# A change to a kernel

A Trainium2 kernel in raw Bass. Each change is traced through the code before it is run; then its result is given, and at the end why.

## The inputs

The reference program's inputs, by name, type and shape:

~~~text
x: float32 [3125, 128]
src: int32 [100000]
dst: int32 [100000]
edge_type_4: int32 [100000]
edge_weight: float32 [100000]
L0_gnn_W1w: float32 [128, 128]
L0_gnn_W1b: float32 [128]
L0_gnn_U1w: float32 [128, 128]
L0_gnn_U1b: float32 [128]
L0_gnn_W2w: float32 [128, 128]
L0_gnn_W2b: float32 [128]
L0_gnn_U2w: float32 [128, 128]
L0_gnn_U2b: float32 [128]
L0_gnn_W3w: float32 [128, 128]
L0_gnn_W3b: float32 [128]
L0_gnn_U3w: float32 [128, 128]
L0_gnn_U3b: float32 [128]
L0_gnn_bn_g: float32 [128]
L0_gnn_bn_b: float32 [128]
L0_gnn_m_w0: float32 [128, 128]
L0_gnn_m_b0: float32 [128]
L0_gnn_m_bng: float32 [128]
L0_gnn_m_bnb: float32 [128]
L0_gnn_m_w1: float32 [128, 128]
L0_gnn_m_b1: float32 [128]
L1_gnn_W: float32 [4, 128, 128]
L1_gnn_attn_src: float32 [4, 4, 32]
L1_gnn_attn_dst: float32 [4, 4, 32]
L1_gnn_bias: float32 [128]
L1_gnn_ln_gamma: float32 [128]
L1_gnn_ln_beta: float32 [128]
L2_gnn_q_w: float32 [128, 128]
L2_gnn_q_b: float32 [128]
L2_gnn_k_w: float32 [128, 128]
L2_gnn_v_w: float32 [128, 128]
L2_gnn_out_w: float32 [128, 128]
L2_gnn_out_b: float32 [128]
L2_gnn_g1: float32 [128]
L2_gnn_b1: float32 [128]
L2_gnn_lin1_w: float32 [512, 128]
L2_gnn_lin1_b: float32 [512]
L2_gnn_lin2_w: float32 [128, 512]
L2_gnn_lin2_b: float32 [128]
L2_gnn_g2: float32 [128]
L2_gnn_b2: float32 [128]
L3_gnn_Wm: float32 [257, 128]
L3_gnn_bm: float32 [128]
L3_gnn_W1: float32 [256, 128]
L3_gnn_b1: float32 [128]
L3_gnn_W2: float32 [128, 128]
L3_gnn_b2: float32 [128]
~~~

## The kernel

This version passes the check below. Parts that the changes do not touch are left out, as marked.

~~~python
from contextlib import ExitStack, contextmanager
import concourse.bass as bass
from concourse import mybir
F32 = mybir.dt.float32
F16 = mybir.dt.float16
BF16 = mybir.dt.bfloat16
I32 = mybir.dt.int32
ALU = mybir.AluOpType
ACT = mybir.ActivationFunctionType
AX = mybir.AxisListType
P = 128
N, D, E = 3125, 128, 100000
# ... lines 13 to 15 left out
HALF = 14
BODY = 2 * HALF
# ... lines 18 to 40 left out
FOUND = 4
BATCH = FOUND * P
# ... lines 43 to 51 left out
HS = D + H1
ARENA = 35040
BIG = 1e30
# ... lines 55 to 73 left out
    eng.nop(nofuse=True)
# ... lines 75 to 85 left out
def allocate(nc, ctx):
# ... lines 87 to 118 left out
    m.edge_w = sb("edge_w", [P, D])
# ... lines 120 to 123 left out
    m.psum = ctx.enter_context(nc.psum_tensor("psum", [P, 8, 512], F32))
# ... lines 125 to 156 left out
def setup_phase(nc, m, I):
    with phase(nc, "setup_phase") as sem:
        A = Arena(m)
# ... lines 160 to 204 left out
        ps = m.psum
        WGROUPS = SLOTS // 4
        (S_DSTF, S_LOI, S_HII, S_LO, S_HI, S_PREV) = range(1, 7)
        with nc.Block() as block:
            @block.gpsimd
            def _(eng):
# ... lines 211 to 236 left out
                eng.memset(neutral[:, R1 - RH:R1 + D], -BIG).then_inc(const, 1)
# ... lines 238 to 269 left out
            def _(eng):
# ... lines 271 to 286 left out
                eng.dma_start(m.edge_w[:, :], I["L3_gnn_Wm"][2 * D, :].partition_broadcast(P)).then_inc(l_small, 16)
# ... lines 288 to 345 left out
            def _(eng):
# ... lines 347 to 399 left out
                step(eng.tensor_scalar(m.reset[:, :], m.keep[:, :], -1.0, BIG, ALU.add, ALU.mult))
# ... lines 401 to 413 left out
                for r in range(REL):
                    step(eng.tensor_scalar(m.other_rel[:, :, r], typf, float(r), -BIG, ALU.not_equal, ALU.mult))
# ... lines 416 to 418 left out
                step(eng.tensor_scalar(m.whole_neg[:, :], ps[:, 5, 0:P], -1.0, BIG, ALU.add, ALU.mult))
# ... lines 420 to 432 left out
def layer0_edges(nc, m, I):
    with phase(nc, "layer0_edges") as sem:
        A = Arena(m)
# ... lines 436 to 452 left out
        ps = m.psum
# ... lines 454 to 457 left out
        carried = sem("x_carried")
# ... lines 459 to 467 left out
        summed = sem("rows_summed")
# ... lines 469 to 476 left out
        with nc.Block() as block:
            @block.sync
            def _(eng):
# ... lines 480 to 486 left out
                with eng.Fori(0, TURNS - 1) as i:
                    hold(eng, carried, i * BODY + 2)
# ... lines 489 to 492 left out
                    hold(eng, carried, i * BODY + HALF + 2)
# ... lines 494 to 497 left out
                hold(eng, carried, (TURNS - 1) * BODY + 2)
# ... lines 499 to 526 left out
            def _(eng):
# ... lines 528 to 533 left out
                eng.engine_nop().then_inc(carried, 1)
# ... lines 535 to 559 left out
                def group(i, g, started):
# ... lines 561 to 563 left out
                    for s in grouped(g) + [placed(g)]:
                        j = s % HALF
                        prev = xr[h][:, j - 1, :] if j else xr[1 - h][:, HALF - 1, :]
                        eng.wait_ge(carried, i * BODY + s + 1)
                        eng.scalar_tensor_tensor(out=xr[h][:, j, :], in0=prev, scalar=keeps[:, s:s + 1], in1=xr[h][:, j, :],
                                                 op0=ALU.mult, op1=ALU.add).then_inc(carried, 1)
                    eng.wait_ge(keys_in[h], 16 * i + 16)
                    eng.wait_ge(summed, i * GROUPS + g + 1)
# ... lines 572 to 584 left out
                def turn(i, started):
                    eng.wait_ge(carried, i * BODY + 1)
# ... lines 587 to 612 left out
            def _(eng):
# ... lines 614 to 616 left out
                eng.nop().then_inc(summed, DEEP)
# ... lines 618 to 627 left out
                def turn(i, started):
                    for g in range(GROUPS):
# ... lines 630 to 634 left out
                        t.then_inc(summed, 1)
# ... lines 636 to 643 left out
            def _(eng):
# ... lines 645 to 647 left out
                def keep_rows(i, v):
                    i, v = (i - 1, v + GROUPS) if v < 0 else (i, v)
                    k = len(grouped(v))
                    eng.wait_ge(summed, i * GROUPS + v + 1 + DEEP)
# ... lines 652 to 656 left out
                def turn(i, started):
# ... lines 658 to 660 left out
                    for g in range(GROUPS):
                        h, q = g // PER_HALF, g // 2
                        eng.wait_ge(summed, i * GROUPS + g + 1)
                        for k, s in enumerate(grouped(g)):
                            eng.wait_ge(carried, i * BODY + s + 2)
                            eng.activation(xv[g % DEEP][:, k, 0:D], xr[h][:, s % HALF, :], ACT.Copy, scale=vals[:, s:s + 1]).then_inc(weighed, 1)
                        s = placed(g)
                        eng.wait_ge(carried, i * BODY + s + 2)
                        if g % 2 == 0:
                            eng.wait_ge(put, i * PLACED + g + 2)
                        eng.activation(xp[q][:, g % 2, :], xr[h][:, s % HALF, :], ACT.Copy, scale=vals[:, s:s + 1]).then_inc(weighed, 1)
# ... lines 672 to 685 left out
    def __init__(self, eng, sem, start=0):
        self.eng, self.sem, self.n = eng, sem, start
# ... lines 688 to 702 left out
def layer0_nodes(nc, m, I):
    with phase(nc, "layer0_nodes") as sem:
        A = Arena(m)
# ... lines 706 to 713 left out
        sd_b, scale, shift = A(1), A(1), A(1)
# ... lines 715 to 722 left out
        ps = m.psum
# ... lines 724 to 755 left out
        with nc.Block() as block:
# ... lines 757 to 845 left out
            def _(eng):
# ... lines 847 to 864 left out
                for k, (at, n) in enumerate(CHUNKS):
                    eng.activation(hT[:, at:at + n], oT[:, at:at + n], ACT.Relu, bias=shift, scale=scale).then_inc(h_made, 1)
# ... lines 867 to 872 left out
                for k, (at, n) in enumerate(CHUNKS):
                    eng.activation(h2T[:, at:at + n], gT[:, at:at + n], ACT.Relu, bias=shift, scale=scale).then_inc(h2_made, 1)
# ... lines 875 to 890 left out
            def _(eng):
# ... lines 892 to 913 left out
                def norm(var, root, scaled, g, b):
# ... lines 915 to 918 left out
                    v.then(eng.tensor_tensor(scale, sd_b, c(g), ALU.mult))
                    v.then(eng.tensor_tensor(sd_b, mv_b[:, 0:1], scale, ALU.mult))
# ... lines 921 to 965 left out
        self.before = before
# ... lines 967 to 970 left out
def maxima_step(eng, step, resets, e, fwd, top, gap):
# ... lines 972 to 976 left out
    if step == 1:
        return eng.tensor_tensor_scan(flat(fwd), resets[:, 0:n], flat(e), -BIG, ALU.add, ALU.max)
    if step == 2:
        return eng.tensor_tensor_scan(flat(top)[:, ::-1], resets[:, 1:n + 1][:, ::-1], flat(fwd)[:, ::-1], -BIG, ALU.add, ALU.max)
    return eng.scalar_tensor_tensor(out=gap, in0=top, scalar=FLOOR, in1=e, op0=ALU.max, op1=ALU.subtract)
# ... lines 982 to 987 left out
def layer1_edges(nc, m, I):
    with phase(nc, "layer1_edges") as sem:
        A = Arena(m)
# ... lines 991 to 995 left out
        feat = [A(HALF, HS) for _ in range(RING - 1)]
        W = HALF * HS
        feat.append(m.xT[:, 0:W].rearrange("p (t f) -> p t f", f=HS))
# ... lines 999 to 1015 left out
        scored, weighed, summed = sem("score_steps"), sem("weight_steps"), sem("sum_steps")
# ... lines 1017 to 1035 left out
        with nc.Block() as block:
            @block.sync
            def _(eng):
                for c in range(2):
                    eng.dma_start(ed_all[:, c * T // 2:(c + 1) * T // 2, :], lanes(m.seg_dst)[:, c * T // 2:(c + 1) * T // 2, :]).then_inc(ed_in[c], 16)
                with eng.Fori(0, LOOPS) as i:
                    for k in range(RING):
                        hold(eng, summed, sums_before(i, k) + SUMS1)
# ... lines 1044 to 1048 left out
            def _(eng):
                eng.indirect_dma_start(out=ed_first, out_offset=None, in_=m.dst1,
                                       in_offset=bass.IndirectOffsetOnAxis(ap=m.lane_first[:, 0:1], axis=0)).then_inc(ed_first_in, 16)
                with eng.Fori(0, LOOPS) as i:
                    for k in range(RING):
# ... lines 1054 to 1056 left out
                        for j in range(HALF):
                            eng.indirect_dma_start(out=feat[k][:, j, :], out_offset=None, in_=m.table1,
                                                   in_offset=bass.IndirectOffsetOnAxis(ap=idx[k][:, j:j + 1], axis=0)).then_inc(landed[k], 16)
            @block.scalar
            def _(eng):
# ... lines 1062 to 1078 left out
                def exponentials(i, k):
# ... lines 1080 to 1084 left out
                    eng.activation(ex[k % 2], gap[k % 2], ACT.Exp, scale=-1.0).then_inc(exped, 1)
                    stage_resets(*half(i, k + 2))
                def set_apart(i, k, ts):
                    for t in ts:
                        eng.wait_ge(summed, sums_before(i, k) - SUMS1 + OLD1 + t + 1)
                        for r in range(REL - (t < BY_DVE)):
                            eng.activation(apart[:, t, r * D:(r + 1) * D], feat[k][:, t, 0:D], ACT.Copy, scale=hot[k % 2][:, t, r:r + 1]).then_inc(masked, 1)
                def turn(i, last):
                    for k in range(RING):
# ... lines 1094 to 1099 left out
                        hold(eng, summed, sums_before(i, k))
# ... lines 1101 to 1107 left out
                eng.wait_ge(summed, sums_before(LOOPS, 0))
                fill(RING - 1)
            @block.vector
            def _(eng):
                f = Steps(eng, begun)
                for h in range(2):
                    f.put(eng.memset(resets[h], -BIG))
                    f.put(eng.memset(all_keeps[h], 0.0))
                    f.put(eng.memset(sums[h], 0.0))
                f.put(eng.memset(fwd, -BIG))
                f.put(eng.memset(top[RING - 1], -BIG))
# ... lines 1119 to 1121 left out
                eng.engine_nop().then_inc(summed, SUMS1)
# ... lines 1123 to 1137 left out
                def score(i, k, step):
                    now = e[:, :, 1:COLS]
                    eng.wait_ge(scored, SCORES1 * nth(i, k) + step + 1)
                    if step == 0:
                        eng.wait_ge(landed[k], 16 * HALF * (i + 1))
                        eng.wait_ge(marks, nth(i, k) + 1)
                        ins = eng.tensor_tensor(score4, feat[k][:, :, D:HS], ed[:, edges(i, k), :], ALU.add)
# ... lines 1145 to 1152 left out
                def weigh(i, k, step):
# ... lines 1154 to 1156 left out
                    elif step > 1:
                        eng.wait_ge(weighed, weighed_before(i, k) + step)
                        eng.wait_ge(hot_made, nth(i, k) + 1)
                        eng.tensor_tensor(apart[:, 0:BY_DVE, (REL - 1) * D:], feat[k][:, 0:BY_DVE, 0:D],
                                          hot[k % 2][:, 0:BY_DVE, REL - 1:REL].broadcast_to([P, BY_DVE, D]), ALU.mult).then_inc(weighed, 1)
                    else:
                        eng.wait_ge(weighed, weighed_before(i, k) + 1)
                        by_head = feat[k][:, :, 0:D].rearrange("p t (a d) -> p t a d", d=D1)
                        eng.tensor_tensor(by_head, by_head, spread(weight, 3, [P, HALF, H1, D1]), ALU.mult).then_inc(weighed, 1)
                def add_up(i, k, weighs=True, scores=True):
                    v = LoopSteps(eng, summed, sums_before(i, k))
# ... lines 1168 to 1205 left out
def carry_sums(nc, m, states, chunks, heads):
    with phase(nc, f"carry_sums_{heads}") as sem:
        A = Arena(m)
# ... lines 1209 to 1213 left out
        add = [A(2, P) for _ in range(C)]
# ... lines 1215 to 1218 left out
        ps = m.psum
# ... lines 1220 to 1228 left out
        with nc.Block() as block:
# ... lines 1230 to 1257 left out
            def _(eng):
                v = Steps(eng, vec)
                end = m.lane_end
                for c in range(C):
# ... lines 1262 to 1266 left out
                    v.put(eng.memset(run[c][:, 2, 0:1], -BIG))
                    v.wait()
                    eng.engine_nop().then_inc(wide_made, 1)
                for c in range(C):
                    eng.wait_ge(turned, c + 1)
                    v.then(eng.tensor_tensor_scan(run[c][:, 2, 1:P + 1], m.whole_neg[:, :], ps[:, c, 2 * P:3 * P], -BIG, ALU.add, ALU.max))
# ... lines 1273 to 1310 left out
def layer1_nodes(nc, m, I):
    with phase(nc, "layer1_nodes") as sem:
        A = Arena(m)
# ... lines 1314 to 1323 left out
        ps = m.psum
# ... lines 1325 to 1341 left out
        with nc.Block() as block:
# ... lines 1343 to 1413 left out
            def _(eng):
                v = Steps(eng, vec)
                scale = float(D2) ** -0.5
                v.put(eng.tensor_tensor(kept_in, m.xN[:, :, :], spread(r("L1_gnn_bias"), 1, [P, NB, D]), ALU.add))
                v.put(eng.tensor_tensor(shifted, m.xN[:, :, :], spread(r("L1_gnn_ln_beta"), 1, [P, NB, D]), ALU.add))
                v.put(eng.tensor_scalar(q_bias, r("L2_gnn_q_b"), scale, None, ALU.mult))
# ... lines 1420 to 1465 left out
                def queries(k):
                    b0, b1 = blocks(k)
                    eng.wait_ge(qkv_sum, k + 1)
                    eng.scalar_tensor_tensor(out=q2[:, b0:b1, :], in0=ps[:, 2 + k % 2, 0:CHUNKS[k][1]].rearrange("p (b f) -> p b f", f=D), scalar=scale,
# ... lines 1470 to 1474 left out
def layer2_edges(nc, m, I):
    with phase(nc, "layer2_edges") as sem:
        A = Arena(m)
# ... lines 1478 to 1493 left out
        carried = sem("queries_carried")
        scored, summed = sem("score_steps"), sem("sum_steps")
# ... lines 1496 to 1509 left out
        with nc.Block() as block:
            @block.sync
            def _(eng):
                def load(i, k):
                    eng.dma_start(q[k % RING], lanes(m.seg_rows)[:, edges(i, k), :]).then_inc(q_in[k % RING], 16)
                def turn(i, last):
                    for k in range(RING):
                        hold(eng, carried, carried_before(i, k) + 1)
                        if k == 0 or not last:
                            load(i, k + RING - 1)
                        hold(eng, summed, sums_before(i, k) + SUMS2)
# ... lines 1521 to 1540 left out
            def _(eng):
# ... lines 1542 to 1550 left out
                with eng.Fori(0, LOOPS) as i:
                    for k in range(RING):
# ... lines 1553 to 1556 left out
                        eng.activation(ex[h], gap[h], ACT.Exp, scale=-1.0).then_inc(exped, 1)
                        stage_marks(k, edges(i, k + 2))
                        hold(eng, summed, sums_before(i, k) - SUMS2 + OLD2)
# ... lines 1560 to 1565 left out
            def _(eng):
                f = Steps(eng, begun)
                for h in range(2):
                    f.put(eng.memset(resets[h], -BIG))
                f.put(eng.memset(fwd, -BIG))
                f.put(eng.memset(rows[1][:, HALF - 1, 0:MAX], 0.0))
                f.put(eng.memset(rows[1][:, HALF - 1, MAX:R2], -BIG))
# ... lines 1573 to 1576 left out
                eng.engine_nop().then_inc(carried, 1)
                eng.engine_nop().then_inc(scored, 1)
                eng.engine_nop().then_inc(summed, SUMS2)
# ... lines 1580 to 1582 left out
                def carry(i, k, j):
# ... lines 1584 to 1586 left out
                    eng.wait_ge(carried, carried_before(i, k) + j)
                    eng.scalar_tensor_tensor(out=q[k][:, j, :], in0=q[k][:, j - 1, :] if j else q[k - 1][:, HALF - 1, :],
                                             scalar=carry_keeps[k % 2][:, j:j + 1], in1=q[k][:, j, :], op0=ALU.mult, op1=ALU.add).then_inc(carried, 1)
                def score(i, k, step):
                    eng.wait_ge(scored, scores_before(i, k) + step)
                    if step == 0:
                        eng.wait_ge(landed[k], 16 * HALF * (i + 1))
                        eng.wait_ge(carried, carried_before(i, k) + HALF)
# ... lines 1595 to 1600 left out
                def add_up(i, k, scores=True, carries=True):
                    v = LoopSteps(eng, summed, sums_before(i, k))
# ... lines 1603 to 1636 left out
def layer2_nodes(nc, m, I):
    with phase(nc, "layer2_nodes") as sem:
        A = Arena(m)
# ... lines 1640 to 1652 left out
        sd_b, scale, shift = A(1), A(1), A(1)
# ... lines 1654 to 1656 left out
        ps = m.psum
# ... lines 1658 to 1678 left out
        with nc.Block() as block:
# ... lines 1680 to 1756 left out
            def _(eng):
# ... lines 1758 to 1769 left out
                for k, (at, n) in enumerate(CHUNKS):
                    eng.activation(bT[:, at:at + n], sT[:, at:at + n], ACT.Identity, bias=shift, scale=scale).then_inc(b_made, 1)
# ... lines 1772 to 1780 left out
                for k, (at, n) in enumerate(CHUNKS):
                    eng.activation(sT[:, at:at + n], sT[:, at:at + n], ACT.Identity, bias=shift, scale=scale).then_inc(b2_made, 1)
# ... lines 1783 to 1798 left out
            def _(eng):
# ... lines 1800 to 1809 left out
                    eng.wait_ge(state_in[k], 16 * (b1 - b0))
                    t = top[:, b0:b1, :]
                    v.then(eng.tensor_tensor(t, own[:, b0:b1, :], st[:, b0:b1, MAX:R2], ALU.max))
                    v.put(eng.tensor_tensor(ex4[:, 0, b0:b1, :], st[:, b0:b1, MAX:R2], t, ALU.subtract))
                    v.then(eng.tensor_tensor(ex4[:, 1, b0:b1, :], own[:, b0:b1, :], t, ALU.subtract))
                    eng.engine_nop().then_inc(expo, 1)
                def values(k):
                    b0, b1 = blocks(k)
                    d, a, own_values = den[:, b0:b1, :], aN[:, b0:b1, :], kvn[:, b0:b1, D:2 * D]
                    eng.wait_ge(exped, k + 1)
                    v.then(eng.tensor_tensor(d, st[:, b0:b1, SUM:MAX], ex4[:, 0, b0:b1, :], ALU.mult))
                    v.then(eng.tensor_tensor(d, d, ex4[:, 1, b0:b1, :], ALU.add))
                    v.then(eng.tensor_scalar(d, d, 1e-16, None, ALU.add))
                    v.then(eng.reciprocal(d, d))
                    for j in range(2):
                        v.put(eng.tensor_tensor(ex4[:, j, b0:b1, :], ex4[:, j, b0:b1, :], d, ALU.mult))
                    v.wait()
                    for j, x in ((0, a), (1, own_values)):
                        x4 = x.rearrange("p b (a d) -> p b a d", d=D2)
                        v.put(eng.tensor_tensor(x4, x4, spread(ex4[:, j, b0:b1, :], 3, [P, b1 - b0, H2, D2]), ALU.mult))
                    v.wait()
                    eng.tensor_tensor(a, a, own_values, ALU.add).then_inc(a_made, 1)
                def sums(k):
                    at, n = CHUNKS[k]
                    eng.wait_ge(o_sum, k + 1)
                    eng.scalar_tensor_tensor(out=sT[:, at:at + n], in0=ps[:, 2 + k % 2, 0:n], scalar=c("L2_gnn_out_b"), in1=m.xT[:, at:at + n],
                                             op0=ALU.add, op1=ALU.add).then_inc(s_made, 1)
                    moments(s_made, k)
                def moments(made, k):
                    at, n = REALCH[k]
                    eng.wait_ge(made, k + 1)
                    v.put(eng.bn_stats(st_b[:, k, :], sT[:, at:at + n]))
                in_turns((own_scores, exponents, values, None, sums))
                def norm(var, root, scaled, gamma, beta):
                    v.wait()
                    eng.bn_aggr(mv_b, st_b).then_inc(var, 1)
                    eng.wait_ge(root, 1)
                    v.then(eng.reciprocal(sd_b, sd_b))
                    v.then(eng.tensor_tensor(scale, sd_b, c(gamma), ALU.mult))
                    v.then(eng.tensor_tensor(sd_b, mv_b[:, 0:1], scale, ALU.mult))
                    eng.tensor_tensor(shift, c(beta), sd_b, ALU.subtract).then_inc(scaled, 1)
                    eng.wait_ge(scaled, 1)
                norm(var1, root1, scale1, "L2_gnn_g1", "L2_gnn_b1")
                for k in range(NCH + 1):
                    if k < NCH:
                        hk = hid[k % 2][:, :, 0:CHUNKS[k][1]]
                        eng.wait_ge(hid_made, FF * (k + 1))
                        eng.scalar_tensor_tensor(out=hk, in0=hk, scalar=0.01, in1=hk, op0=ALU.mult, op1=ALU.max).then_inc(leaky, 1)
                    if k == 0:
                        continue
                    at, n = CHUNKS[k - 1]
                    eng.wait_ge(l2_sum, k)
                    eng.scalar_tensor_tensor(out=sT[:, at:at + n], in0=ps[:, 4 + (k - 1) % 2, 0:n], scalar=c("L2_gnn_lin2_b"), in1=bT[:, at:at + n],
                                             op0=ALU.add, op1=ALU.add).then_inc(s2_made, 1)
                    moments(s2_made, k - 1)
                norm(var2, root2, scale2, "L2_gnn_g2", "L2_gnn_b2")
                def outputs(k):
                    b0, b1 = blocks(k)
                    eng.wait_ge(n_t, k + 1)
                    eng.tensor_tensor(y[:, b0:b1, :], ps[:, 6 + k % 2, 0:CHUNKS[k][1]].rearrange("p (b f) -> p b f", f=D), m.xN[:, b0:b1, :], ALU.add).then_inc(y_made, 1)
                    eng.wait_ge(y_made, k + 1)
                    for b in range(b0, b1):
                        v.put(eng.bn_stats(st_n[:, b, :], y[:, b, :]))
                    v.wait()
                    for b in range(b0, b1):
                        v.put(eng.bn_aggr(mv_n[:, b, :], st_n[:, b, :]))
                    v.wait()
                    eng.engine_nop().then_inc(varn, 1)
                def norm_behind(k):
                    b0, b1 = blocks(k)
                    eng.wait_ge(rootn, k + 1)
                    v.then(eng.reciprocal(sd_n[:, b0:b1], sd_n[:, b0:b1]))
                    for b in range(b0, b1):
                        v.put(eng.tensor_scalar(m.xN[:, b, :], y[:, b, :], mv_n[:, b, 0:1], sd_n[:, b:b + 1], ALU.subtract, ALU.mult))
                    v.wait()
                    eng.engine_nop().then_inc(x_made, 1)
                in_turns((outputs, None, norm_behind))
def out2(out, k, n):
    return out[:, k % 2, 0:n // P, :]
def layer3_edges(nc, m, I):
# ... lines 1890 to 1896 stand in the diff
        parts = [A(NB, D, dt=BF16) for _ in range(3)]
        keys = A(BATCH, dt=F16)
        hot = [A(BATCH, dt=BF16) for _ in range(NB)]
        turned_rows = A(BATCH)
        resets = [A(D, HALF + 1) for _ in range(2)]
        act_vals = A(BODY)
        idx = [A(HALF, dt=I32) for _ in range(2)]
        block_ids = A(NB)
# ... lines 1905 to 1911 stand in the diff
        high_made, rest_made, mid_made, low_made = sem("high_parts"), sem("rests"), sem("middle_parts"), sem("low_parts")
        keys_in, hot_made, hot_used = sem("keys_landed"), sem("one_hots_made"), sem("one_hots_used")
        evicted, turned = sem("rows_evicted"), sem("rows_turned")
        vals_staged, scaled = sem("weights_staged"), sem("weights_scaled")
        spread_out = [sem(f"resets_spread{h}") for h in range(2)]
        summed, found_summed, carried, scanned = sem("messages_summed"), sem("found_messages_summed"), sem("maxima_carried"), sem("halves_scanned")
        turned_back = [sem(f"states_made{h}") for h in range(2)]
        staged = [sem(f"indices_staged{h}") for h in range(2)]
        landed = [sem(f"rows_landed{h}") for h in range(2)]
        stored = [sem(f"states_stored{h}") for h in range(2)]
        TAB_HALF = [(0, NB // 2), (NB // 2, NB)]
        with nc.Block() as block:
            @block.sync
            def _(eng):
                for k, (a, b) in enumerate(TAB_HALF):
                    eng.dma_start(tab[:, a:b, :], m.table3.rearrange("(b p) f -> p b f", p=P)[:, a:b, :]).then_inc(tab_in[k], 16)
                def load_keys(t):
                    eng.dma_start(keys, m.src_lanes[t, :].rearrange("t l -> (t l)").partition_broadcast(P)).then_inc(keys_in, 16)
                def store(i, h):
                    hold(eng, turned_back[h], i + 1)
                    eng.dma_start(lanes(m.rows3)[:, bass.ds(i * BODY + h * HALF, HALF), :], rows[h]).then_inc(stored[h], 16)
                for h in range(2):
                    eng.nop().then_inc(stored[h], 16)
                load_keys(bass.ds(BODY + BODY - FOUND, FOUND))
                store(0, 0)
                with eng.Fori(1, TURNS - 1) as i:
                    hold(eng, hot_made, i * NB)
                    load_keys(bass.ds(i * BODY + 2 * BODY - FOUND, FOUND))
                    store(i - 1, 1)
                    store(i, 0)
                store(TURNS - 2, 1)
                store(TURNS - 1, 0)
                store(TURNS - 1, 1)
                for h in range(2):
                    eng.wait_ge(stored[h], 16 * TURNS + 16)
            @block.gpsimd
            def _(eng):
                eng.iota(block_ids, [[P, NB]], base=-HALF_N, channel_multiplier=1,
                         allow_small_or_imprecise_dtypes=True).then_inc(ids_made, 1)
                def gather(i, h, n):
                    hold(eng, staged[h], i + 1)
                    for j in range(n):
                        eng.indirect_dma_start(out=feat[h][:, j, :], out_offset=None, in_=m.table3,
                                               in_offset=bass.IndirectOffsetOnAxis(ap=idx[h][:, j:j + 1], axis=0)).then_inc(landed[h], 16)
                for h in range(2):
                    gather(0, h, HALF)
                with eng.Fori(1, TURNS) as i:
                    hold(eng, summed, 2 * i)
                    gather(i, 0, HALF)
                    hold(eng, summed, 2 * i + 1)
                    gather(i, 1, HALF - FOUND)
            @block.scalar
            def _(eng):
                for h in range(2):
                    eng.activation(idx[h], m.src[:, h * HALF:(h + 1) * HALF], ACT.Copy).then_inc(staged[h], 1)
                def split():
                    for k, (a, b) in enumerate(TAB_HALF):
                        eng.wait_ge(tab_in[k], 16)
                        eng.activation(parts[0][:, a:b, :], tab[:, a:b, :], ACT.Copy).then_inc(high_made, 1)
                    for k, (a, b) in enumerate(TAB_HALF):
                        eng.wait_ge(rest_made, k + 1)
                        eng.activation(parts[1][:, a:b, :], tab[:, a:b, :], ACT.Copy).then_inc(mid_made, 1)
                def next_indices(i, h, before):
# ... lines 1975 to 1989 stand in the diff
                    eng.activation(resets[h][:, :, 1:HALF + 1],
                                   spread(m.reset[:, bass.ds(i * BODY + h * HALF, HALF)], 1, [P, D, HALF]), ACT.Copy).then_inc(spread_out[h], 1)
                def turn_back(i, h):
                    eng.wait_ge(scanned, 2 * i + h + 2)
                    eng.wait_ge(stored[h], 16 * i + 16)
                    eng.activation(rows[h], maxima[h][:, :, 1:HALF + 1].rearrange("p f t -> p t f"), ACT.Copy).then_inc(turned_back[h], 1)
                eng.wait_ge(begun, 2)
                spread_resets(0, 0)
                spread_resets(0, 1)
                scale(0, 0, HALF)
                split()
                next_indices(0, 0, HALF)
                scale(0, 1, HALF)
                turn_back(0, 0)
                spread_resets(1, 0)
                next_indices(0, 1, HALF)
                with eng.Fori(1, TURNS) as i:
                    scale(i, 0, HALF)
                    turn_back(i - 1, 1)
                    spread_resets(i, 1)
                    eng.wait_ge(hot_used, i * NB + NB)
                    eng.wait_ge(turned, i)
                    eng.activation(turned_rows, found, ACT.Copy).then_inc(evicted, 1)
                    next_indices(i, 0, i * HALF + HALF)
                    scale(i, 1, HALF - FOUND)
                    turn_back(i, 0)
                    spread_resets(i + 1, 0)
                    next_indices(i, 1, i * (HALF - FOUND) + HALF)
                turn_back(TURNS - 1, 1)
            @block.tensor
            def _(eng):
                eng.nop().then_inc(turned, 1)
                eng.nop().then_inc(hot_used, NB)
                eng.wait_ge(low_made, 2)
                with eng.Fori(1, TURNS) as i:
                    for b in range(NB):
                        eng.wait_ge(hot_made, i * NB - NB + min(b + LEAD, NB))
                        for p, part in enumerate(parts):
                            t = eng.matmul(found, part[:, b, :], hot[b], start=(b == 0 and p == 0), stop=(b == NB - 1 and p == 2))
                        t.then_inc(hot_used, 1)
                    eng.wait_ge(evicted, i)
                    eng.wait_ge(found_summed, i * FOUND - FOUND + 1)
                    for k in range(FOUND):
                        t = eng.transpose(rows_found[:, k, :], turned_rows[:, k * P:(k + 1) * P], m.ident[:, :])
                    t.then_inc(turned, 1)
            @block.vector
            def _(eng):
                f = Steps(eng, begun)
                for h in range(2):
                    f.put(eng.memset(resets[h], -BIG))
                f.then(eng.memset(maxima[1], -BIG))
                eng.engine_nop().then_inc(found_summed, 1)
                eng.engine_nop().then_inc(scanned, 1)
                eng.engine_nop().then_inc(summed, 1)
                eng.wait_ge(scanned, 1)
                def split():
                    for k, (a, b) in enumerate(TAB_HALF):
                        eng.wait_ge(high_made, k + 1)
                        eng.tensor_tensor(tab[:, a:b, :], tab[:, a:b, :], parts[0][:, a:b, :], ALU.subtract).then_inc(rest_made, 1)
                    for k, (a, b) in enumerate(TAB_HALF):
                        eng.wait_ge(mid_made, k + 1)
                        eng.tensor_tensor(parts[2][:, a:b, :], tab[:, a:b, :], parts[1][:, a:b, :], ALU.subtract).then_inc(low_made, 1)
                def one_hot(k, b):
                    eng.wait_ge(keys_in, 16 * k)
                    eng.wait_ge(hot_used, k * NB - NB + b + 1)
# ... lines 2055 to 2065 stand in the diff
                        for j in range(n, HALF):
                            s = h * HALF + j
                            eng.scalar_tensor_tensor(out=by_edge[:, j + 1, :], in0=m.edge_w[:, :], scalar=act_vals[:, s:s + 1],
                                                     in1=rows_found[:, j - n, :], op0=ALU.mult, op1=ALU.add).then_inc(found_summed, 1)
                    for hot_of in hots[:1]:
                        one_hot(*hot_of)
                    eng.wait_ge(spread_out[h], i + 1)
                    eng.wait_ge(carried, 2 * i + h + 1)
                    eng.wait_ge(summed, 2 * i + h + 2)
                    if n < HALF:
# ... lines 2076 to 2082 stand in the diff
                eng.wait_ge(ids_made, 1)
                half(0, 0, HALF, HALF, [(1, b) for b in range(EARLY)])
                split()
                half(0, 1, HALF, HALF, [(1, b) for b in range(EARLY, NB)])
                with eng.Fori(1, TURNS - 1) as i:
                    half(i, 0, HALF, i * HALF + HALF, [(i + 1, b) for b in range(EARLY)])
                    half(i, 1, HALF - FOUND, i * (HALF - FOUND) + HALF, [(i + 1, b) for b in range(EARLY, NB)])
                last = TURNS - 1
                half(last, 0, HALF, last * HALF + HALF, [])
                half(last, 1, HALF - FOUND, last * (HALF - FOUND) + HALF, [])
                eng.wait_ge(scanned, 2 * TURNS + 1)
                f.then(eng.tensor_copy(m.lane_end[:, 0:D], maxima[1][:, :, HALF]))
def layer3_nodes(nc, m, I, result):
    with phase(nc, "layer3_nodes") as sem:
        A = Arena(m)
        lane_max = A(P + 1)
        row = A(D)
        own = A(NB, D)
        agg = A(NB, D)
        aT, hT = A(NP), A(NP)
        y = A(NB, D)
        st_n = A(NB, 6)
        mv_n = A(NB, 2)
        sd_n = A(NB)
        ps = m.psum
        def r(name):
            return m.rows[:, ROWS.index(name), :]
        NCH = len(CHUNKS)
        row_in, fixed = sem("first_rows_landed"), sem("first_rows_fixed")
        agg_in = [sem(f"maxima_landed{k}") for k in range(NCH)]
        vec = sem("vector_steps")
        l_t, l_made, l_back, merged = sem("lanes_turned"), sem("lane_maxima"), sem("lane_maxima_turned"), sem("rows_merged")
        d_sum, d_made, a_made, a_t, a_k = sem("target_part_summed"), sem("target_part_made"), sem("agg_made"), sem("agg_turned"), sem("agg_kept")
        h_sum, h_made, y_sum, y_made = sem("hidden_summed"), sem("hidden_made"), sem("y_summed"), sem("y_made")
        varn, rootn, x_made, out_done = sem("node_variance"), sem("node_root"), sem("x_made"), sem("result_stored")
        with nc.Block() as block:
            @block.gpsimd
            def _(eng):
                eng.indirect_dma_start(out=row, out_offset=None, in_=m.rows3,
                                       in_offset=bass.IndirectOffsetOnAxis(ap=m.first_end[:, 0:1], axis=0)).then_inc(row_in, 16)
                eng.wait_ge(merged, 1)
                eng.indirect_dma_start(out=m.rows3, out_offset=bass.IndirectOffsetOnAxis(ap=m.first_fix[:, 0:1], axis=0),
                                       in_=row, in_offset=None).then_inc(fixed, 16)
                eng.wait_ge(fixed, 16)
                for k in range(NCH):
                    for b in range(*blocks(k)):
                        eng.indirect_dma_start(out=agg[:, b, :], out_offset=None, in_=m.rows3,
                                               in_offset=bass.IndirectOffsetOnAxis(ap=m.end[:, b:b + 1], axis=0)).then_inc(agg_in[k], 16)
            @block.sync
            def _(eng):
                for k in range(NCH):
                    b0, b1 = blocks(k)
                    eng.wait_ge(x_made, k + 1)
                    if b1 < NB:
                        eng.dma_start(result[b0 * P:b1 * P, :].rearrange("(b p) f -> p b f", p=P), m.xN[:, b0:b1, :]).then_inc(out_done, 16)
                    else:
                        eng.dma_start(result[b0 * P:N, :], m.xN[0:TAIL, b0, :]).then_inc(out_done, 16)
                eng.wait_ge(out_done, 16 * NCH)
            @block.tensor
            def _(eng):
                def turn(k):
                    eng.wait_ge(a_made, k + 1)
                    if k >= 2:
                        eng.wait_ge(a_k, k - 1)
                    for n, b in enumerate(range(*blocks(k))):
                        t = eng.transpose(ps[:, k % 2, n * P:(n + 1) * P], agg[:, b, :], m.ident[:, :])
                    t.then_inc(a_t, 1)
                def hidden(k):
                    at, n = CHUNKS[k]
                    if k >= 2:
                        eng.wait_ge(h_made, k - 1)
                    eng.matmul(ps[:, 4 + k % 2, 0:n], m.w3[:, 2, :], m.xT[:, at:at + n], start=True, stop=False)
                    eng.wait_ge(a_k, k + 1)
                    eng.matmul(ps[:, 4 + k % 2, 0:n], m.w3[:, 3, :], aT[:, at:at + n], start=False, stop=True).then_inc(h_sum, 1)
                def outputs(k):
                    eng.wait_ge(h_made, k + 1)
                    if k >= 2:
                        eng.wait_ge(y_made, k - 1)
                    for n, b in enumerate(range(*blocks(k))):
                        t = eng.matmul(ps[:, 6 + k % 2, n * P:(n + 1) * P], hT[:, b * P:(b + 1) * P], m.w3[:, 4, :], start=True, stop=True)
# ... lines 2163 to 2190 left out
            def _(eng):
                v = Steps(eng, vec)
                v.put(eng.memset(lane_max[:, 0:1], -BIG))
                eng.wait_ge(l_t, 1)
                v.then(eng.tensor_tensor_scan(lane_max[:, 1:P + 1], m.whole_neg[:, :], ps[:, 6, 0:P], -BIG, ALU.add, ALU.max))
# ... lines 2196 to 2261 left out
    arrays, I, outs = {}, {}, []
# ... lines 2263 to 2265 left out
        I[name] = nc.dram_tensor(f"in_{name}_dram", a.shape, _mybir.dt.from_np(a.dtype), kind="ExternalInput").ap()
# ... lines 2267 to 2273 left out
~~~

## The check

Each version is built for the chip and then run in the instruction-level simulator with its race detector on. The run must end, and the outputs must be finite and agree with the reference within bounds. A version can fail by a data race, a semaphore race, a deadlock, NaN or inf, wrong values, a read of memory that it has not written, or a refusal by the build. The simulator fills memory that was never written with NaN and refuses most reads of bytes that still belong to an earlier tile. The race detector takes semaphore waits and drains, with what follows from them, as order. Queue order serves between TensorE's matmuls and transposes, except in the row-tile case below; on another engine it does not order a compute instruction's write after an earlier compute instruction's read, whatever the distance. It also counts as data races, when nothing orders them, two engines on one PSUM bank and 32-partition quadrant, reads included; two matmuls from different row tiles of one tiling mode into one bank and quadrant; and two Pool instructions in which different Q7 cores both read or both write the same 16 partitions, the cores being counted from each operand's start partition. A wait on an engine's compute instruction covers its earlier compute instructions. Most reads of SBUF or PSUM bytes last written under another tensor's name are refused, padding included.

## Change 1, to the kernel above

~~~diff
--- before.py
+++ after.py
@@ -1890,7 +1890,6 @@
     with phase(nc, "layer3_edges") as sem:
         A = Arena(m)
         feat = [A(HALF, D) for _ in range(2)]
-        msg = A(D, HALF + 1)
         maxima = [A(D, HALF + 1) for _ in range(2)]
         rows = [A(HALF, D) for _ in range(2)]
         tab = A(NB, D)
@@ -1905,7 +1904,8 @@
         ps = m.psum
         found = ps[:, 0, :]
         rows_found = ps[:, 2, :].rearrange("p (k f) -> p k f", f=D)
-        scaled_w = ps[:, 4:8, :].rearrange("p a (k f) -> p (a k) f", f=D)[:, 0:HALF, :]
+        msg = ps[:, 4:8, :].rearrange("p a c -> p (a c)")[:, 0:D * (HALF + 1)]
+        by_edge = msg.rearrange("p (f t) -> p t f", t=HALF + 1)
         begun = sem("states_begun")
         ids_made = sem("block_ids_made")
         tab_in = [sem(f"table_landed{k}") for k in range(2)]
@@ -1975,15 +1975,13 @@
                     hold(eng, landed[h], 16 * before)
                     eng.activation(idx[h], m.src[:, bass.ds(i * BODY + BODY + h * HALF, HALF)], ACT.Copy).then_inc(staged[h], 1)
                 def scale(i, h, n):
-                    eng.wait_ge(summed, 2 * i + h + 1)
+                    eng.wait_ge(scanned, 2 * i + h + 1)
                     if h == 0:
-                        if not isinstance(i, int):
-                            eng.wait_ge(found_summed, i * FOUND - FOUND + 1)
                         eng.activation(act_vals, m.val[:, bass.ds(i * BODY, BODY)], ACT.Copy).then_inc(vals_staged, 1)
                         eng.wait_ge(vals_staged, i + 1)
                     for j in range(n):
                         s = h * HALF + j
-                        t = eng.activation(scaled_w[:, j, :], m.edge_w[:, :], ACT.Copy, scale=act_vals[:, s:s + 1])
+                        t = eng.activation(by_edge[:, j + 1, :], m.edge_w[:, :], ACT.Copy, scale=act_vals[:, s:s + 1])
                     t.then_inc(scaled, 1)
                 def spread_resets(i, h):
                     hold(eng, scanned, 2 * i + h)
@@ -2055,11 +2053,10 @@
                     eng.tensor_scalar(hot[b], keys, block_ids[:, b:b + 1], None, ALU.is_equal).then_inc(hot_made, 1)
                 def half(i, h, n, before, hots):
                     eng.wait_ge(scanned, 2 * i + h + 1)
-                    eng.tensor_copy(msg[:, :, 0], maxima[1 - h][:, :, HALF]).then_inc(carried, 1)
                     eng.wait_ge(landed[h], 16 * before)
                     eng.wait_ge(scaled, 2 * i + h + 1)
-                    by_edge = msg.rearrange("p f t -> p t f")
-                    eng.tensor_tensor(by_edge[:, 1:n + 1, :], feat[h][:, 0:n, :], scaled_w[:, 0:n, :], ALU.add).then_inc(summed, 1)
+                    eng.tensor_tensor(by_edge[:, 1:n + 1, :], feat[h][:, 0:n, :], by_edge[:, 1:n + 1, :], ALU.add).then_inc(summed, 1)
+                    eng.tensor_copy(by_edge[:, 0, :], maxima[1 - h][:, :, HALF]).then_inc(carried, 1)
                     if n < HALF:
                         eng.wait_ge(turned, i + 1)
                         eng.wait_ge(vals_staged, i + 1)
@@ -2076,7 +2073,7 @@
                         eng.wait_ge(found_summed, i * FOUND + 1)
                     eng.wait_ge(turned_back[h], i)
                     eng.tensor_tensor_scan(maxima[h].rearrange("p f t -> p (f t)"), resets[h].rearrange("p f t -> p (f t)"),
-                                           msg.rearrange("p f t -> p (f t)"), -BIG, ALU.add, ALU.max).then_inc(scanned, 1)
+                                           msg, -BIG, ALU.add, ALU.max).then_inc(scanned, 1)
                     for hot_of in hots[1:]:
                         one_hot(*hot_of)
                 EARLY = HALF - 1
~~~

### Trace

1. The diff, hunk by hunk.
 - Hunk 1 removes the SBUF tile `msg = A(D, HALF + 1)`: 128 × 15 fp32, 7680 bytes per partition.
 - Hunk 2 removes `scaled_w` in banks 4 to 7. `msg` becomes the first 1920 fp32 of those banks, and `by_edge` is its (t, f) view, with step 1 in t and step 15 in f.
 - Hunk 3 makes `scale` wait on `scanned` instead of `summed`, drops its `found_summed` wait, and has ScalarE write `by_edge[:, j + 1, :]`.
 - Hunk 4 makes the add run in place on `by_edge[:, 1:n + 1, :]`, and moves the carry copy behind it.
 - Hunk 5 makes the scan read the flat `msg`.

2. Shapes and space. Banks 4 to 7 hold 4 × 512 = 2048 fp32, and D·(HALF+1) = 1920 fits. `"p (f t) -> p t f"` with t=15 gives f=128. The top index used is 127·15 + 14 = 1919. SBUF use falls. The other users print as `found = ps[:, 0, :]` (bank 0) and `rows_found = ps[:, 2, :]` (bank 2), so TensorE does not enter banks 4 to 7 in this phase.

3. Operand legality. The activations write fp32 to PSUM from `m.edge_w` in SBUF. The add has `feat[h]` in SBUF and one PSUM input. The found-row `scalar_tensor_tensor` has `m.edge_w` in SBUF, `rows_found` in PSUM, and a PSUM output. The scan has `resets[h]` in SBUF and `msg` in PSUM. The Trainium skill's PSUM page allows a VectorE instruction one PSUM tensor input, and each has one. Every element is 4 bytes, so the rule on narrow writes is met. GpSimd and DMA touch only `feat`, `tab`, `rows` and the like, not `msg`.

4. Can one instruction span banks? Each `by_edge[:, j + 1, :]` steps 15 across all four banks. The one-bank limit is stated for a matmul's output; the Trainium skill's SBUF page records ScalarE and VectorE PSUM writes and reads continuing into the next bank of the same partition. Nothing is left against the span.

5. Is every byte written before the scan? In (0,0) and (0,1), n=14: ScalarE writes slots 1 to 14, the add rewrites them, and the copy writes slot 0. In (i,1) for i≥1, n=10: slots 1 to 10 come from scale plus add, and `range(n, HALF)` gives j=10..13, slots 11 to 14. Slot 0 comes from the copy. All 15 are covered under the one name `psum`.

6. Values of `scanned`: the engine nop makes it 1, and scan (i,h) makes it 2i+h+2. `eng.wait_ge(scanned, 2 * i + h + 1)` in `scale` therefore means that the preceding half's scan is done. For scale(0,0) it is 1, the nop. For scale(0,1) it is 2, scan (0,0). For scale(5,0) it is 11, scan (4,1). For the last turn, scale(TURNS-1,1) waits for 2·TURNS, scan (TURNS-1,0).

7. Can ScalarE and VectorE meet in banks 4 to 7? After scan (i,h-1), VectorE runs one-hots in SBUF, then `half` waits `eng.wait_ge(scaled, 2 * i + h + 1)` before the add. The copy, which formerly preceded that wait, now follows it; had it stayed in front it would have shared banks with the activations. The found writes come after the add. Then the scan ends the span and releases the next scale. The two engines alternate strictly in these four banks.

8. Does the scan see its inputs on its own engine? The add raises `summed` to 2i+h+2 and the copy raises `carried` to 2i+h+1; the scan is behind `eng.wait_ge(carried, 2 * i + h + 1)`, `eng.wait_ge(summed, 2 * i + h + 2)`, and for n<14 `eng.wait_ge(found_summed, i * FOUND + 1)`, which counts 1 + 4i. The next writes of `msg` by VectorE follow `eng.wait_ge(scanned, ...)` at the head of `half`. The in-place add reads and writes the same elements with one pattern, so no shifted overlap arises.

9. The removed waits. Was `found_summed` in `scale` needed for `act_vals`? Its VectorE readers are the found sums of (i-1,1). Scan (i-1,1) waits for `found_summed` at (i-1)·4+1, and `scale(i, 0)` waits for `scanned` 2i+1, which that scan makes. The ScalarE readers in scale(i-1,1) also matter, as queue order does not order a write after a read. Their last one increments `scaled`, the add (i-1,1) waits for 2i, and the scan follows. Both readers precede the new write.

10. The removed `summed` wait protected `scaled_w`, which is gone. The gathers keep their own holds on `summed`. `next_indices` keeps its hold on `landed`, and eviction keeps `hot_used` and `turned`.

11. Does the later release make a cycle? Prologue: scale(0,0) needs `scanned` 1. Scan (0,0) needs `spread_out[0]` 1, issued earlier by ScalarE, and one-hot (1,0) with keys 16 and `hot_used` NB preset. VectorE reaches `split` and feeds `rest_made`, so ScalarE reaches scale(0,1), for which scan (0,0) is already done.

12. Middle trip, i=5. scale(5,0) needs scan (4,1). That scan needs `spread_out[1]` 5 from spread_resets(4,1), `turned_back[1]` 4 from turn_back(3,1), `scaled` 10 from scale(4,1), and `turned` 5, which rests on `evicted` 4. ScalarE issued all of these in its trip 4. Its gather needs `staged[1]` 5, issued at the end of trip 3. One-hot (5,13) needs keys from sync trip 4, loaded before that trip's stores.
 scale(5,1) needs scan (5,0), which needs `spread_out[0]` 6 from the end of trip 4, `turned_back[0]` 5 and scale(5,0), all earlier. Eviction 5 needs the turn-5 one-hots, the last made behind scan (4,1). None waits on a later ScalarE instruction. The last turn has no one-hots and the same counts.

13. Carry copy moved: it reads `maxima[1 - h]`, complete by the `scanned` wait at the head of `half`. The next overwrite of that buffer is the following scan, beyond this scan's `carried` wait. Arithmetic is the same: feat plus weight times edge_w, slot 0 the carried maximum.

14. Weighing. No fault is found on any schedule. The riskiest new access is ScalarE's write of `by_edge` into banks that VectorE scans; `eng.wait_ge(scanned, 2 * i + h + 1)` closes one side, and `eng.wait_ge(scaled, 2 * i + h + 1)` ahead of the add and the moved copy closes the other. The forecast is that the version passes.

Verdict before the run: it passes the check (chance of passing: 90 in 100).

### Result

The version passed the check. It also gave the right result on a Trainium2 chip.

## Why change 1 passed

A near version failed with a data race:

~~~text
PsumBankConflict: PSUM bank conflict (core 0): Activation WRITE(psum) and the earlier DVE WRITE(psum) both use PSUM bank 4, partitions 0-31, and nothing orders them: the earlier instruction is DVE instruction #6760 and engine Activation is only synchronized with DVE instructions through #6758.
Prior Instruction I-10274 : DVE TensorCopy wait:S[layer3_edges_halves_scanned]>=1 out=[dt.float32@psum_set+2048:[[4096, 128], [15, 128]]] in=[dt.float32@arena_set+5518:[[35040, 128], [15, 128]]]  update:S[layer3_edges_maxima_carried]++1
[cut]
~~~

From that version to this one:

~~~diff
--- before.py
+++ after.py
@@ -2054,8 +2054,8 @@
                 def half(i, h, n, before, hots):
                     eng.wait_ge(scanned, 2 * i + h + 1)
-                    eng.tensor_copy(by_edge[:, 0, :], maxima[1 - h][:, :, HALF]).then_inc(carried, 1)
                     eng.wait_ge(landed[h], 16 * before)
                     eng.wait_ge(scaled, 2 * i + h + 1)
                     eng.tensor_tensor(by_edge[:, 1:n + 1, :], feat[h][:, 0:n, :], by_edge[:, 1:n + 1, :], ALU.add).then_inc(summed, 1)
+                    eng.tensor_copy(by_edge[:, 0, :], maxima[1 - h][:, :, HALF]).then_inc(carried, 1)
                     if n < HALF:
                         eng.wait_ge(turned, i + 1)
~~~

The riskiest place is banks 4 to 7, where ScalarE's `scale` now writes the weighted rows that VectorE adds to and scans. One side is closed by `eng.wait_ge(scanned, 2 * i + h + 1)` in `scale`, which holds ScalarE until the preceding scan has ended. The other is closed by `eng.wait_ge(scaled, 2 * i + h + 1)`, provided every VectorE access to `by_edge` in that half stands behind it.

The near version had `eng.tensor_copy(by_edge[:, 0, :], ...)` ahead of that wait. Its message names a VectorE TensorCopy waiting for `scanned` ≥ 1, writing at element 2048 = 4 × 512, the start of bank 4: the carry copy of half (0,0). The Activation named with it is likely `scale(0,0)`, which is released by the same `scanned` value 1, so nothing orders the two.

They write different slots, t = 0 against 1 to 14. The deciding rule is the message's and the Trainium skill's PSUM page alike: two engines on one bank and 32-partition quadrant collide whatever the address. Moving the copy behind the add puts it after `scaled`. In the kernel before the change the early copy was safe because `msg` was an SBUF tile, apart from `scaled_w` in PSUM.

The trace in hindsight. Step 7 decided it: it placed the carry copy behind the `scaled` wait and said that in front it "would have shared banks with the activations", which the near version's message confirms. Recounted: `scanned` is 11 after scan (4,1), `scaled` is 10 after `scale(4,1)`, `turned` is 5 after turn 4, and 127·15 + 14 = 1919. Steps 10 and 12 lean on `hold`, whose body is left out. The result settles the doubts of steps 4 and 11 to 13: writes spanning banks, progress and values within the bounds hold in the simulator, and the right result on the chip shows it there for this run.

To carry over. When a VectorE-only SBUF buffer moves into PSUM banks that ScalarE also writes, check that every access of either engine, even to disjoint columns, stands behind a wait on the other, since the hazard is per bank and quadrant.
